# A change to a kernel

A Trainium2 kernel in raw Bass. Each change is traced through the code before it is run; then its result is given, and at the end why.

## The inputs

From the reference program:

~~~python
kernel_name = 'mk_dlrm_tower_d1_rec_r8_f29b60'
~~~

The reference program's inputs, by name, type and shape:

~~~text
r_dense_features: float32 [2048, 128]
ids: int32 [2048, 26]
tbl_0: float32 [1000, 128]
tbl_1: float32 [125000, 128]
tbl_2: float32 [12500, 128]
tbl_3: float32 [1250, 128]
tbl_4: float32 [12500, 128]
tbl_5: float32 [1000, 128]
tbl_6: float32 [1250, 128]
tbl_7: float32 [1000, 128]
tbl_8: float32 [1000, 128]
tbl_9: float32 [1000, 128]
tbl_10: float32 [12500, 128]
tbl_11: float32 [1000, 128]
tbl_12: float32 [1250, 128]
tbl_13: float32 [1250, 128]
tbl_14: float32 [1250, 128]
tbl_15: float32 [1000, 128]
tbl_16: float32 [1000, 128]
tbl_17: float32 [12500, 128]
tbl_18: float32 [1250, 128]
tbl_19: float32 [1250, 128]
tbl_20: float32 [1000, 128]
tbl_21: float32 [1000, 128]
tbl_22: float32 [1250, 128]
tbl_23: float32 [1000, 128]
tbl_24: float32 [1250, 128]
tbl_25: float32 [12500, 128]
W_top1: float32 [607, 512]
b_top1: float32 [512]
W_top2: float32 [512, 256]
b_top2: float32 [256]
W_top3: float32 [256, 1]
~~~

## The kernel

This version passes the check below. Lines that stand in the diff are not repeated here, as marked.

~~~python
from contextlib import ExitStack
import numpy as np
import concourse.bass as bass
# ... lines 4 to 9 stand in the diff
P = 128
TABLES = 26
# ... lines 12 to 18 stand in the diff
GATHERED_TABLES = [f for f in range(TABLES) if f not in HOT_TABLES]
GATHERED = len(GATHERED_TABLES)
FEATURES = [0] + [1 + f for f in GATHERED_TABLES + HOT_TABLES]
# ... lines 22 to 27 stand in the diff
TILES = GROUP // P
SLOTS = 2 * TILES
HALF = N // 2
UNITS = HALF + 1
CHUNKS = 3
UNIT_P = UNITS * N // CHUNKS
H1, H2 = 512, 256
H1_CHUNKS, H2_CHUNKS = H1 // P, H2 // P
BLOCK = 4
BLOCK_COLS = BLOCK * N
TILE_BLOCKS = P // BLOCK
GROUP_BLOCKS = GROUP // BLOCK
BANK_BLOCKS = 512 // BLOCK_COLS
ROUND_BLOCKS = BANK_BLOCKS
TILE_ROUNDS = TILE_BLOCKS // ROUND_BLOCKS
ROUNDS = TILES * TILE_ROUNDS
PER_BANK = 4
TILE_BANKS = -(-HOT_FEATURE // PER_BANK)
# ... lines 46 to 59 stand in the diff
    with ctx:
        def sb(name, shape, dtype):
            return ctx.enter_context(nc.sbuf_tensor(name, shape, dtype))
        def ps(name, shape):
            return ctx.enter_context(nc.psum_tensor(name, shape, F32))
        def sem(name):
            return ctx.enter_context(nc.semaphore(name))
# ... lines 67 to 105 stand in the diff
        hot_ids_loaded = sem("hot_ids_loaded")
        selector_ready = sem("selector_ready")
        hot_ids_ready = sem("hot_ids_ready")
        one_hot_ready = sem("one_hot_ready")
# ... lines 110 to 130 stand in the diff
            return [f for f in features(u) if f > 0]
        def gram_slot(i):
            return gram_ps[:, i % 2, 0:BANK_BLOCKS * BLOCK_COLS].rearrange("p (q s m) -> p q s m", s=BLOCK, m=N)
        def unit_slot(buf, s, r, first, last):
            at = units[32 * s:32 * s + 32, buf, first:last, r * ROUND_BLOCKS:(r + 1) * ROUND_BLOCKS]
            return at.rearrange("p k q -> p q k")
        block = ctx.enter_context(nc.Block())
        @block.sync
        def _(sp):
            def load_ids(t, slot):
                sp.dma_start(ids_sb[:, slot, :], ids[bass.ds(t * P, P), :]).then_inc(ids_loaded[slot], 16)
# ... lines 142 to 175 stand in the diff
            load_hot_table(0)
            load_hot_table(1)
            for slot in range(1, SLOTS):
                load_ids(slot, slot)
            for t2 in range(TILES):
                load_dense(t2, t2)
# ... lines 182 to 209 stand in the diff
                        pool.wait_ge(transposed, TILE_BANKS * (SLOTS * i + slot - TILES) + u + 1)
                        pool.sem_inc(gathers_begun, 1)
                    for f in gathers(u):
                        table = GATHERED_TABLES[f - 1]
                        nc.gpsimd.indirect_dma_start(
                            rows[:, t2, f, :], None, tables[table],
                            bass.IndirectOffsetOnAxis(ids_sb[:, slot, table:table + 1], 0)).then_inc(gathered[t2][u], 16)
            pool.wait_ge(hot_ids_zeroed, 1)
            nc.gpsimd.dma_start(hot_ids_sb[0:HOT, :], hot_ids).then_inc(hot_ids_loaded, 16)
            for slot in range(SLOTS):
                gather(0, slot, slot < TILES)
            with pool.Fori(1, TILE_COUNT // SLOTS) as i:
                for slot in range(SLOTS):
# ... lines 223 to 258 stand in the diff
                for t2 in range(TILES):
                    for step, n in [(x[0], int(x[1:])) for x in steps[t2]]:
                        if step == "G":
# ... lines 262 to 298 stand in the diff
                for s in range(BLOCK):
                    rows_taken = late_sb[32 * s:32 * s + 32, None, :].to_broadcast([32, BANK_BLOCKS, HALF])
# ... lines 301 to 348 stand in the diff
            group(GROUPS - 1, 1, LAST_STEPS)
        @block.tensor
        def _(pe):
            def transposes(g, buf, t2, u, first=False):
                use = t2 * TILE_BANKS + u
                if u == 0:
# ... lines 355 to 388 stand in the diff
                slot = buf * TILES + t2
                for i in range(ROUND_BLOCKS):
                    b = n * ROUND_BLOCKS + i
                    last = nc.tensor.matmul(gram_ps[:, r % 2, i * BLOCK_COLS:(i + 1) * BLOCK_COLS],
                                            embed_t[:, slot, b * BLOCK:(b + 1) * BLOCK, :],
                                            embed_t[:, slot, b * BLOCK:(b + 1) * BLOCK, 0:N],
                                            start=True, stop=True)
                last.then_inc(gram_ready, 1)
# ... lines 397 to 421 stand in the diff
                    for step, n in [(x[0], int(x[1:])) for x in steps[t2]]:
                        if step == "G":
                            gram(g, buf, t2, n, first)
                        elif step == "Q":
                            transposes(*next_tile(g, buf, t2), n)
# ... lines 427 to 433 stand in the diff
            pe.wait_ge(selector_ready, 1)
            pe.wait_ge(hot_ids_loaded, 16)
# ... lines 436 to 454 stand in the diff
        return P + i * N - i * (i + 1) // 2 + (j - i - 1)
    seen, rows = set(), -np.ones((N, UNITS), int)
    for k in range(UNITS):
        for n in range(N):
            m = k - 1 if k and k <= n < k + HALF else HALF + k
            row = pair(FEATURES[n], FEATURES[m]) if n != m else -1
            if row not in seen | {-1}:
                seen.add(row)
                rows[n, k] = row
    assert len(seen) == N * (N - 1) // 2
    return rows.reshape(-1)
def by_partition(x):
    return np.ascontiguousarray(x.reshape(-1, P).T)
def kernel(**inputs):
    import concourse.bacc as bacc
    from concourse.bass_utils import run_bass_kernel_spmd
    a = {name: np.asarray(x) for name, x in inputs.items()}
    pairs = P + N * (N - 1) // 2
    w1 = a["W_top1"]
    where = unit_rows()
    w1_units = np.zeros((UNITS * N, H1), w1.dtype)
    w1_units[where >= 0] = w1[where[where >= 0]]
    late = np.zeros((BLOCK, 32, HALF), np.int32)
    for k in range(1, UNITS):
        late[:, k:k + HALF, k - 1] = 1
    given = {
        "dense": a["r_dense_features"], "ids": a["ids"], "hot_ids": np.ascontiguousarray(a["ids"].T[HOT_TABLES]),
        "row_numbers": np.arange(HOT_ROWS, dtype=np.float32).reshape(HOT_P, HOT_STEPS),
        **{f"table{f}": a[f"tbl_{f}"] for f in range(TABLES)},
        "w1_dense": np.ascontiguousarray(w1[0:P]), "w1_again": np.ascontiguousarray(w1[pairs:]), "w1_units": w1_units,
        "b1": by_partition(a["b_top1"]), "w2": a["W_top2"], "b2": by_partition(a["b_top2"]), "w3": by_partition(a["W_top3"]),
        "identity": np.eye(P, dtype=np.float32), "late_rows": late.reshape(P, HALF),
    }
    nc = bacc.Bacc("TRN2", target_bir_lowering=False, num_devices=1)
    aps = {n: nc.dram_tensor(n, x.shape, mybir.dt.from_np(x.dtype), kind="ExternalInput").ap() for n, x in given.items()}
    y = nc.dram_tensor("y", (B, 1), F32, kind="ExternalOutput").ap()
    bounce = nc.dram_tensor("bounce", (UNITS * N, GROUP), F32, kind="Internal").ap()
    tables = [aps.pop(f"table{f}") for f in range(TABLES)]
    dlrm_tower(nc, tables=tables, bounce=bounce, y=y, **aps)
    result = run_bass_kernel_spmd(nc, [given], core_ids=[0])
    return result.results[0]["y"]
~~~

## The check

Each version is built for the chip and then run in the instruction-level simulator with its race detector on. The run must end, and the outputs must be finite and agree with the reference within bounds. A version can fail by a data race, a semaphore race, a deadlock, NaN or inf, wrong values, a read of memory that it has not written, or a refusal by the build. The simulator fills memory that was never written with NaN and refuses most reads of bytes that still belong to an earlier tile.

## Change 1, to the kernel above

~~~diff
--- before.py
+++ after.py
@@ -4,6 +4,7 @@
 from concourse import mybir
 F32 = mybir.dt.float32
 F32R = mybir.dt.float32r
+F16 = mybir.dt.float16
 I32 = mybir.dt.int32
 ALU = mybir.AluOpType
 ACT = mybir.ActivationFunctionType
@@ -12,7 +13,7 @@
 N = TABLES + 1
 B = 2048
 HOT_ROWS = 1000
-HOT = 7
+HOT = 8
 ROWS = [1000, 125000, 12500, 1250, 12500, 1000, 1250, 1000, 1000, 1000, 12500, 1000, 1250, 1250, 1250, 1000, 1000,
         12500, 1250, 1250, 1000, 1000, 1250, 1000, 1250, 12500]
 HOT_TABLES = [f for f in range(TABLES) if ROWS[f] == HOT_ROWS][:HOT]
@@ -22,6 +23,8 @@
 HOT_FEATURE = 1 + GATHERED
 HOT_P = 125
 HOT_STEPS = HOT_ROWS // HOT_P
+HALF_STEPS = HOT_STEPS // 2
+LOOKUPS = 2 * HOT
 TILE_COUNT = B // P
 GROUP = 256
 GROUPS = B // GROUP
@@ -46,14 +49,14 @@
 TRANSPOSE_USES = TILES * TILE_BANKS
 MLP_USES = H1_CHUNKS + H2_CHUNKS + 1
 STEPS = [
-    "B0 G0 Q0 G1 Q1 H0 G2 Q2 H1 G3 M0 G4 M1 Q3 M2 G5 M3 H2 M4 G6 M5 Q4 G7 M6".split(),
-    "G0 Q0 H3 G1 Q1 G2 H4 Q2 G3 G4 H5 Q3 G5 G6 Q4 G7 H6".split(),
+    "B0 G0 H0 Q0 G1 H1 G2 Q1 H2 G3 H3 Q2 G4 H4 S0 Q3 W0 G5 H5 W1 M0 G6 W2 M1 G7 M2 Q4 M3 H6 M4 M5".split(),
+    "G0 M6 H7 G1 Q0 H8 G2 H9 Q1 G3 H10 G4 H11 Q2 G5 H12 W3 Q3 G6 H13 W4 H14 G7 Q4 H15".split(),
 ]
 LAST_STEPS = [
-    "G0 G1 G2 G3 G4 G5 M0 G6 M1 G7 M2 M3 Q0 M4 Q1 M5 Q2 M6 Q3 Q4".split(),
+    "G0 G1 G2 G3 G4 G5 G6 G7 S0 M0 M1 M2 M3 Q0 M4 Q1 M5 Q2 M6 Q3 Q4".split(),
     "G0 G1 G2 G3 G4 G5 G6 G7".split(),
 ]
-FIRST_STEPS = "H0 H1 Q0 H2 Q1 H3 Q2 H4 Q3 H5 Q4 H6".split()
+FIRST_STEPS = "H0 H1 H2 Q0 H3 H4 H5 Q1 H6 H7 H8 Q2 H9 H10 H11 Q3 H12 H13 Q4 H14 H15".split()
 WIDE = 32
 def dlrm_tower(nc, dense, ids, hot_ids, row_numbers, tables, w1_dense, w1_again, w1_units, b1, w2, b2, w3, identity, late_rows, bounce, y):
     ctx = ExitStack()
@@ -67,39 +70,53 @@
         identity_sb = sb("identity_sb", [P, P], F32)
         late_sb = sb("late_sb", [P, HALF], I32)
         w1d_sb = sb("w1d_sb", [P, H1], F32)
-        w1u_sb = sb("w1u_sb", [UNIT_P, CHUNKS, H1], F32)
-        w2_sb = sb("w2_sb", [P, H1_CHUNKS, H2], F32)
+        w1u_hi = sb("w1u_hi", [UNIT_P, CHUNKS, H1], F32R)
+        w1u_lo = sb("w1u_lo", [UNIT_P, CHUNKS, H1], F32R)
+        w2_hi = sb("w2_hi", [P, H1_CHUNKS, H2], F32R)
+        w2_lo = sb("w2_lo", [P, H1_CHUNKS, H2], F32R)
         w3_sb = sb("w3_sb", [P, H2_CHUNKS], F32)
         b1_sb = sb("b1_sb", [P, H1_CHUNKS], F32)
         b2_sb = sb("b2_sb", [P, H2_CHUNKS], F32)
         ids_sb = sb("ids_sb", [P, SLOTS, TABLES], I32)
         rows = sb("rows", [P, TILES, HOT_FEATURE, P], F32)
-        hot_ids_sb = sb("hot_ids_sb", [P, B], F32R)
-        selector = sb("selector", [P, HOT, HOT_P], F32R)
+        hot_ids_sb = sb("hot_ids_sb", [P, B], F16)
+        selector = sb("selector", [P, HOT], F16)
         row_numbers_sb = sb("row_numbers_sb", [HOT_P, HOT_STEPS], F32)
         table_hi = sb("table_hi", [HOT_P, HOT, HOT_STEPS, P], F32R)
         table_lo = sb("table_lo", [HOT_P, HOT, HOT_STEPS, P], F32R)
-        one_hot = sb("one_hot", [HOT_P, 2, HOT_STEPS, GROUP], F32R)
+        one_hot = sb("one_hot", [HOT_P, 2, HALF_STEPS, GROUP], F32R)
         embed_t = sb("embed_t", [P, SLOTS, P, WIDE], F32)
         units = sb("units", [P, 2, UNITS, GROUP_BLOCKS], F32)
-        packed = sb("packed", [UNIT_P, CHUNKS, GROUP], F32)
-        hidden1 = sb("hidden1", [P, H1_CHUNKS, GROUP], F32)
-        hidden2 = sb("hidden2", [P, H2_CHUNKS, GROUP], F32)
-        y_sb = sb("y_sb", [1, 2, GROUP], F32)
-        raw_tables = [units[0:HOT_P].rearrange("p a k q -> p (a k q)")[:, 0:HOT_STEPS * P].rearrange("p (j d) -> p j d", d=P),
-                      hidden1[0:HOT_P].rearrange("p c b -> p (c b)").rearrange("p (j d) -> p j d", d=P)]
-        w1a_sb = hidden2[:, :, :].rearrange("p c b -> p (c b)")
+        packed_hi = sb("packed_hi", [UNIT_P, CHUNKS, GROUP], F32R)
+        packed_lo = sb("packed_lo", [UNIT_P, CHUNKS, GROUP], F32R)
+        hidden1_hi = sb("hidden1_hi", [P, H1_CHUNKS, GROUP], F32R)
+        hidden1_lo = sb("hidden1_lo", [P, H1_CHUNKS, GROUP], F32R)
+        scratch = sb("scratch", [P, 4, GROUP], F32)
+        y_sb = sb("y_sb", [P, TILE_COUNT], F32)
+        packed_raw = scratch[0:UNIT_P, 0:CHUNKS, :]
+        hidden1_raw = scratch[:, 0:2, :]
+        hidden2 = scratch[:, 2:4, :]
+        y_rows = scratch[0:TILE_COUNT, 0, 0:P]
+        raw_tables = []
+        for k in range(HOT):
+            place = embed_t[0:HOT_P, TILES:SLOTS].rearrange("p t b f -> p (t b f)")
+            at = place[:, k * HOT_STEPS * P:(k + 1) * HOT_STEPS * P]
+            raw_tables.append(at.rearrange("p (j d) -> p j d", d=P))
+        landing = [scratch[:, 0:2, :].rearrange("p c b -> p (c b)"), scratch[:, 2:4, :].rearrange("p c b -> p (c b)"),
+                   units[:, 1].rearrange("p k q -> p (k q)")[:, 0:H1]]
+        w1a_sb = landing[2]
         transpose_ps = ps("transpose_ps", [P, 2, PER_BANK, P])
         gram_ps = ps("gram_ps", [P, 2, 512])
         hot_ids_ps = ps("hot_ids_ps", [P, 512])
         hot_ps = ps("hot_ps", [P, 512])
         mlp_ps = ps("mlp_ps", [P, 2, 512])
         weights_loaded = sem("weights_loaded")
+        pieces_loaded = sem("pieces_loaded")
         const_loaded = sem("const_loaded")
         ids_loaded = [sem(f"ids_loaded{i}") for i in range(SLOTS)]
         gathered = [[sem(f"gathered{i}_{u}") for u in range(TILE_BANKS)] for i in range(TILES)]
         dense_loaded = [sem(f"dense_loaded{i}") for i in range(TILES)]
-        raw_loaded = [sem(f"raw_loaded{i}") for i in range(2)]
+        raw_loaded = [sem(f"raw_loaded{k}") for k in range(HOT)]
         hi_split = sem("hi_split")
         lo_split = sem("lo_split")
         hot_ids_zeroed = sem("hot_ids_zeroed")
@@ -110,21 +127,26 @@
         hot_ready = sem("hot_ready")
         hot_copied = sem("hot_copied")
         padding_zeroed = sem("padding_zeroed")
+        weights_hi = sem("weights_hi")
+        weights_lo = sem("weights_lo")
         w1_summed = sem("w1_summed")
         gathers_begun = sem("gathers_begun")
         rounds_begun = sem("rounds_begun")
-        stores_begun = sem("stores_begun")
         transposed = sem("transposed")
-        embed_even = sem("embed_even")
-        embed_odd = sem("embed_odd")
+        embed_copied = sem("embed_copied")
         gram_ready = sem("gram_ready")
         late_copied = sem("late_copied")
         early_copied = sem("early_copied")
         units_stored = sem("units_stored")
         units_packed = sem("units_packed")
+        units_hi = sem("units_hi")
+        units_lo = sem("units_lo")
+        hidden1_split = sem("hidden1_split")
         mlp_ready = sem("mlp_ready")
         mlp_copied = sem("mlp_copied")
         y_stored = sem("y_stored")
+        pieces = [(landing[c][0:UNIT_P], w1u_hi[:, c, :], w1u_lo[:, c, :]) for c in range(CHUNKS)]
+        pieces.append((scratch[:, :, :], w2_hi[:, :, :], w2_lo[:, :, :]))
         def features(u):
             return range(PER_BANK * u, min(HOT_FEATURE, PER_BANK * (u + 1)))
         def gathers(u):
@@ -142,34 +164,23 @@
             def load_dense(t, t2):
                 sp.dma_start(rows[:, t2, 0, :], dense[bass.ds(t * P, P), :]).then_inc(dense_loaded[t2], 16)
             def load_hot_table(k):
-                if k >= 2:
-                    sp.wait_ge(lo_split, k - 1)
-                sp.dma_start(raw_tables[k % 2], tables[HOT_TABLES[k]].rearrange("(p j) d -> p j d", p=HOT_P)).then_inc(
-                    raw_loaded[k % 2], 16)
+                sp.dma_start(raw_tables[k], tables[HOT_TABLES[k]].rearrange("(p j) d -> p j d", p=HOT_P)).then_inc(
+                    raw_loaded[k], 16)
             def pack(g, buf):
                 sp.wait_ge(early_copied, ROUNDS * (g + 1))
                 for s in range(BLOCK):
                     sp.dma_start(bounce.rearrange("(n k) (s q) -> s n k q", n=N, s=BLOCK)[s],
                                  units[32 * s:32 * s + N, buf, :, :]).then_inc(units_stored, 16)
                 sp.wait_ge(units_stored, 16 * BLOCK * (g + 1))
-                sp.dma_start(packed[:, :, :], bounce.rearrange("(p c) b -> p c b", c=CHUNKS)).then_inc(units_packed, 16)
-            def store_y(g, buf):
-                sp.wait_ge(mlp_copied, MLP_USES * (g + 1) + 1)
-                sp.dma_start(y[bass.ds(g * GROUP, GROUP), :].rearrange("(a b) c -> a (b c)", a=1),
-                             y_sb[0:1, buf, :]).then_inc(y_stored, 16)
-            def group(g, buf, loads=(True, True), stores=True, stored=True):
+                sp.dma_start(packed_raw, bounce.rearrange("(p c) b -> p c b", c=CHUNKS)).then_inc(units_packed, 16)
+            def group(g, buf, loads=(True, True)):
                 for t2 in range(TILES):
                     if loads[0]:
                         sp.wait_ge(transposed, TRANSPOSE_USES * g + TILE_BANKS * (t2 + 1))
                         load_dense(TILES * (g + 1) + t2, t2)
                     if loads[1]:
                         load_ids(TILES * (g + 2) + t2, buf * TILES + t2)
-                if stored:
-                    sp.wait_ge(y_stored, 16 * (g - 1))
-                    sp.sem_inc(stores_begun, 1)
                 pack(g, buf)
-                if stores:
-                    store_y(g - 1, 1 - buf)
             load_ids(0, 0)
             sp.dma_start(identity_sb[:, :], identity).then_inc(const_loaded, 16)
             sp.dma_start(row_numbers_sb[:, :], row_numbers).then_inc(const_loaded, 16)
@@ -182,28 +193,29 @@
             sp.dma_start(late_sb[:, :], late_rows).then_inc(const_loaded, 16)
             for k in range(2, HOT):
                 load_hot_table(k)
+            for c in range(CHUNKS):
+                sp.dma_start(pieces[c][0], w1_units.rearrange("(p c) h -> c p h", c=CHUNKS)[c]).then_inc(pieces_loaded, 16)
             sp.dma_start(w1d_sb[:, :], w1_dense).then_inc(weights_loaded, 16)
-            sp.dma_start(w1a_sb, w1_again).then_inc(weights_loaded, 16)
-            sp.dma_start(w1u_sb[:, :, :], w1_units.rearrange("(p c) h -> p c h", c=CHUNKS)).then_inc(weights_loaded, 16)
             sp.dma_start(b1_sb[:, :], b1).then_inc(weights_loaded, 16)
-            sp.dma_start(w2_sb[:, :, :], w2.rearrange("(c p) h -> p c h", p=P)).then_inc(weights_loaded, 16)
             sp.dma_start(b2_sb[:, :], b2).then_inc(weights_loaded, 16)
             sp.dma_start(w3_sb[:, :], w3).then_inc(weights_loaded, 16)
-            group(0, 0, stores=False, stored=False)
-            group(1, 1, stored=False)
-            with sp.Fori(1, GROUPS // 2 - 1) as i:
+            sp.wait_ge(weights_lo, CHUNKS)
+            sp.dma_start(scratch[:, :, :], w2.rearrange("(c p) h -> p c h", p=P)).then_inc(weights_loaded, 16)
+            sp.dma_start(w1a_sb, w1_again).then_inc(weights_loaded, 16)
+            with sp.Fori(0, GROUPS // 2 - 1) as i:
                 group(2 * i, 0)
                 group(2 * i + 1, 1)
             group(GROUPS - 2, 0, loads=(True, False))
             group(GROUPS - 1, 1, loads=(False, False))
-            store_y(GROUPS - 1, 1)
-            sp.wait_ge(y_stored, 16 * GROUPS)
+            sp.wait_ge(mlp_copied, MLP_USES * GROUPS + 2)
+            sp.dma_start(y.rearrange("(t p) c -> t (p c)", p=P), y_rows).then_inc(y_stored, 16)
+            sp.wait_ge(y_stored, 16)
         @block.gpsimd
         def _(pool):
-            def gather(i, slot, first, between=None):
+            def gather(i, slot, first):
                 t2 = slot % TILES
                 pool.wait_ge(ids_loaded[slot], 16 * (i + 1))
-                if first is False and slot >= 0:
+                if not first:
                     pool.sem_inc(gathers_begun, 1)
                 for u in range(TILE_BANKS):
                     if not first:
@@ -223,36 +235,39 @@
                     gather(i, slot, False)
         def next_tile(g, buf, t2):
             return (g, buf, 1) if t2 == 0 else (g + 1, 1 - buf, 0)
-        def copy_transposes(copy, t2, u, buf):
-            f = features(u)
-            bank = (t2 * TILE_BANKS + u) % 2
-            out = embed_t[:, buf * TILES + t2, :, f[0]:f[-1] + 1].rearrange("p b n -> p n b")
-            return copy(out, transpose_ps[:, bank, 0:len(f), :])
         @block.scalar
         def _(act):
             def embed_copy(g, buf, t2, u):
                 use = t2 * TILE_BANKS + u
-                if use % 2 == 0:
-                    act.wait_ge(transposed, TRANSPOSE_USES * g + use + 1)
-                    copy_transposes(nc.scalar.copy, t2, u, buf).then_inc(embed_even, 1)
+                act.wait_ge(transposed, TRANSPOSE_USES * g + use + 1)
+                f = features(u)
+                out = embed_t[:, buf * TILES + t2, :, f[0]:f[-1] + 1].rearrange("p b n -> p n b")
+                nc.scalar.copy(out, transpose_ps[:, use % 2, 0:len(f), :]).then_inc(embed_copied, 1)
             def mlp_copy(g, buf, m):
                 act.wait_ge(mlp_ready, MLP_USES * g + m + 1)
                 src = mlp_ps[:, m % 2, 0:GROUP]
                 if m < H1_CHUNKS:
-                    nc.scalar.activation(hidden1[:, m, :], src, ACT.Relu, bias=b1_sb[:, m:m + 1]).then_inc(mlp_copied, 1)
+                    if m >= 2:
+                        act.wait_ge(hidden1_split, H1_CHUNKS * g + m - 1)
+                    nc.scalar.activation(hidden1_raw[:, m % 2, :], src, ACT.Relu, bias=b1_sb[:, m:m + 1])
+                    nc.scalar.activation(hidden1_hi[:, m, :], src, ACT.Relu, bias=b1_sb[:, m:m + 1]).then_inc(mlp_copied, 1)
                 elif m < H1_CHUNKS + H2_CHUNKS:
                     c = m - H1_CHUNKS
-                    nc.scalar.activation(hidden2[:, c, :], src, ACT.Relu, bias=b2_sb[:, c:c + 1]).then_inc(mlp_copied, 1)
+                    nc.scalar.activation(hidden2[:, c, :].rearrange("p (q s) -> p s q", s=BLOCK),
+                                         src.rearrange("p (s q) -> p s q", s=BLOCK),
+                                         ACT.Relu, bias=b2_sb[:, c:c + 1]).then_inc(mlp_copied, 1)
                 else:
-                    out = y_sb[0:1, buf, :].rearrange("p (q s) -> p s q", s=BLOCK)
-                    nc.scalar.copy(out, src[0:1, :].rearrange("p (s q) -> p s q", s=BLOCK)).then_inc(mlp_copied, 1)
+                    nc.scalar.copy(y_sb[:, bass.ds(g * TILES, TILES)], src[:, 0:TILES]).then_inc(mlp_copied, 1)
+            def units_upper(g):
+                act.wait_ge(units_packed, 16 * (g + 1))
+                nc.scalar.copy(packed_hi[:, :, :], packed_raw).then_inc(units_hi, 1)
             def late_columns(g, buf, r):
                 act.wait_ge(gram_ready, ROUNDS * g + r + 1)
                 for s in range(BLOCK):
                     last = nc.scalar.copy(unit_slot(buf, s, r, 0, UNITS), gram_slot(r)[32 * s:32 * s + 32, :, s, HALF:N])
                 last.then_inc(late_copied, 1)
             def hot_copy(g, k, buf):
-                act.wait_ge(hot_ready, HOT * g + k + 1)
+                act.wait_ge(hot_ready, LOOKUPS * g + 2 * (k + 1))
                 out = embed_t[:, buf * TILES:(buf + 1) * TILES, :, HOT_FEATURE + k]
                 nc.scalar.copy(out, hot_ps[:, 0:GROUP].rearrange("p (t b) -> p t b", t=TILES)).then_inc(hot_copied, 1)
             def group(g, buf, steps, mlp_before=True):
@@ -262,37 +277,45 @@
                             late_columns(g, buf, t2 * TILE_ROUNDS + n)
                         elif step == "Q":
                             embed_copy(*next_tile(g, buf, t2), n)
-                        elif step == "H":
-                            hot_copy(g + 1, n, 1 - buf)
+                        elif step == "H" and n % 2 == 1:
+                            hot_copy(g + 1, n // 2, 1 - buf)
+                        elif step == "S" and mlp_before:
+                            units_upper(g - 1)
                         elif step == "M" and mlp_before:
                             mlp_copy(g - 1, 1 - buf, n)
+                        elif step == "W" and not mlp_before and n < len(pieces):
+                            weights_upper(n)
             act.sem_inc(mlp_copied, 1)
             def split_hi(k):
-                act.wait_ge(raw_loaded[k % 2], 16 * (k // 2 + 1))
-                nc.scalar.copy(table_hi[:, k], raw_tables[k % 2]).then_inc(hi_split, 1)
+                act.wait_ge(raw_loaded[k], 16)
+                nc.scalar.copy(table_hi[:, k], raw_tables[k]).then_inc(hi_split, 1)
+            def weights_upper(n):
+                if n < CHUNKS:
+                    act.wait_ge(pieces_loaded, 16 * CHUNKS)
+                else:
+                    act.wait_ge(weights_loaded, 16 * 6)
+                loaded, hi, _ = pieces[n]
+                nc.scalar.copy(hi, loaded).then_inc(weights_hi, 1)
             split_hi(0)
             for step, n in [(x[0], int(x[1:])) for x in FIRST_STEPS]:
-                if step == "H":
-                    if n + 1 < HOT:
-                        split_hi(n + 1)
-                    hot_copy(0, n, 0)
-                else:
+                if step == "H" and n % 2 == 0 and n // 2 + 1 < HOT:
+                    split_hi(n // 2 + 1)
+                elif step == "H" and n % 2 == 1:
+                    hot_copy(0, n // 2, 0)
+                elif step == "Q":
                     embed_copy(0, 0, 0, n)
             group(0, 0, STEPS, False)
-            act.wait_ge(weights_loaded, 16 * 7)
             with act.Fori(0, GROUPS // 2 - 1) as i:
                 group(2 * i + 1, 1, STEPS)
                 group(2 * i + 2, 0, STEPS)
             group(GROUPS - 1, 1, LAST_STEPS)
+            units_upper(GROUPS - 1)
             for m in range(MLP_USES):
                 mlp_copy(GROUPS - 1, 1, m)
+            act.wait_ge(mlp_ready, MLP_USES * GROUPS + 1)
+            nc.scalar.copy(y_rows, mlp_ps[0:TILE_COUNT, 1, 0:P]).then_inc(mlp_copied, 1)
         @block.vector
         def _(dve):
-            def embed_copy(g, buf, t2, u):
-                use = t2 * TILE_BANKS + u
-                if use % 2 == 1:
-                    dve.wait_ge(transposed, TRANSPOSE_USES * g + use + 1)
-                    copy_transposes(nc.vector.tensor_copy, t2, u, buf).then_inc(embed_odd, 1)
             def early_columns(g, buf, r):
                 dve.wait_ge(late_copied, ROUNDS * g + r + 1)
                 dve.sem_inc(rounds_begun, 1)
@@ -301,48 +324,60 @@
                     last = nc.vector.copy_predicated(unit_slot(buf, s, r, 1, UNITS), rows_taken,
                                                      gram_slot(r)[32 * s:32 * s + 32, :, s, 0:HALF])
                 last.then_inc(early_copied, 1)
-            def make_one_hot(g, k, buf, first=False):
-                i = HOT * g + k
+            def make_one_hot(g, n, first=False):
+                k, half = n // 2, n % 2
                 if not first:
-                    dve.wait_ge(hot_ready, i - 1)
-                dve.wait_ge(hot_ids_ready, i + 1)
-                ids_over = hot_ids_ps[0:HOT_P, None, 0:GROUP].to_broadcast([HOT_P, HOT_STEPS, GROUP])
-                numbers_over = row_numbers_sb[:, :, None].to_broadcast([HOT_P, HOT_STEPS, GROUP])
-                nc.vector.tensor_tensor(one_hot[:, (HOT * buf + k) % 2], ids_over, numbers_over, ALU.is_equal).then_inc(
-                    one_hot_ready, 1)
+                    dve.wait_ge(hot_ready, LOOKUPS * g + n - 1)
+                if half == 0:
+                    dve.wait_ge(hot_ids_ready, HOT * g + k + 1)
+                steps = slice(half * HALF_STEPS, (half + 1) * HALF_STEPS)
+                ids_over = hot_ids_ps[0:HOT_P, None, 0:GROUP].to_broadcast([HOT_P, HALF_STEPS, GROUP])
+                numbers_over = row_numbers_sb[:, steps, None].to_broadcast([HOT_P, HALF_STEPS, GROUP])
+                nc.vector.tensor_tensor(one_hot[:, half], ids_over, numbers_over, ALU.is_equal).then_inc(one_hot_ready, 1)
+            def lower(whole, hi, lo):
+                return nc.vector.tensor_tensor(lo, whole, hi.bitcast(F32), ALU.subtract)
             def split_lo(k):
                 dve.wait_ge(hi_split, k + 1)
-                nc.vector.tensor_tensor(table_lo[:, k], raw_tables[k % 2], table_hi[:, k].bitcast(F32),
-                                        ALU.subtract).then_inc(lo_split, 1)
-            def group(g, buf, steps):
+                lower(raw_tables[k], table_hi[:, k], table_lo[:, k]).then_inc(lo_split, 1)
+            def units_lower(g):
+                dve.wait_ge(units_hi, g + 1)
+                lower(packed_raw, packed_hi[:, :, :], packed_lo[:, :, :]).then_inc(units_lo, 1)
+            def hidden1_lower(g, m):
+                dve.wait_ge(mlp_copied, MLP_USES * g + m + 2)
+                lower(hidden1_raw[:, m % 2, :], hidden1_hi[:, m, :], hidden1_lo[:, m, :]).then_inc(hidden1_split, 1)
+            def group(g, buf, steps, mlp_before=True):
                 for t2 in range(TILES):
                     for step, n in [(x[0], int(x[1:])) for x in steps[t2]]:
                         if step == "G":
                             early_columns(g, buf, t2 * TILE_ROUNDS + n)
-                        elif step == "Q":
-                            embed_copy(*next_tile(g, buf, t2), n)
                         elif step == "B":
-                            make_one_hot(g + 1, 0, 1 - buf)
-                        elif step == "H" and n + 1 < HOT:
-                            make_one_hot(g + 1, n + 1, 1 - buf)
-            nc.vector.memset(hot_ids_sb[:, :].bitcast(F32), 0.0).then_inc(hot_ids_zeroed, 1)
+                            make_one_hot(g + 1, 0)
+                        elif step == "H" and n + 1 < LOOKUPS:
+                            make_one_hot(g + 1, n + 1)
+                        elif step == "S" and mlp_before:
+                            units_lower(g - 1)
+                        elif step == "M" and mlp_before and n < H1_CHUNKS:
+                            hidden1_lower(g - 1, n)
+                        elif step == "W" and not mlp_before and n < len(pieces):
+                            dve.wait_ge(weights_hi, n + 1)
+                            lower(*pieces[n]).then_inc(weights_lo, 1)
+                        elif step == "W" and not mlp_before and n == len(pieces):
+                            dve.wait_ge(weights_loaded, 16 * 6)
+                            nc.vector.tensor_tensor(w1d_sb[:, :], w1d_sb[:, :], w1a_sb, ALU.add).then_inc(w1_summed, 1)
+            nc.vector.memset(hot_ids_sb[:, :], 0.0).then_inc(hot_ids_zeroed, 1)
             dve.wait_ge(const_loaded, 16 * 3)
-            nc.vector.tensor_copy(selector[:, :, :], identity_sb[:, 0:HOT, None].to_broadcast([P, HOT, HOT_P])).then_inc(
-                selector_ready, 1)
-            make_one_hot(0, 0, 0, True)
+            nc.vector.tensor_copy(selector[:, :], identity_sb[:, 0:HOT]).then_inc(selector_ready, 1)
+            make_one_hot(0, 0, first=True)
             split_lo(0)
             for step, n in [(x[0], int(x[1:])) for x in FIRST_STEPS]:
-                if step == "H" and n + 1 < HOT:
-                    make_one_hot(0, n + 1, 0, n == 0)
-                    split_lo(n + 1)
-                elif step == "Q":
-                    embed_copy(0, 0, 0, n)
+                if step == "H" and n + 1 < LOOKUPS:
+                    make_one_hot(0, n + 1, first=n == 0)
+                if step == "H" and n % 2 == 0 and n // 2 + 1 < HOT:
+                    split_lo(n // 2 + 1)
             for slot in range(SLOTS):
                 last = nc.vector.memset(embed_t[:, slot, :, N:WIDE], 0.0)
             last.then_inc(padding_zeroed, 1)
-            group(0, 0, STEPS)
-            dve.wait_ge(weights_loaded, 16 * 7)
-            nc.vector.tensor_tensor(w1d_sb[:, :], w1d_sb[:, :], w1a_sb, ALU.add).then_inc(w1_summed, 1)
+            group(0, 0, STEPS, False)
             with dve.Fori(0, GROUPS // 2 - 1) as i:
                 group(2 * i + 1, 1, STEPS)
                 group(2 * i + 2, 0, STEPS)
@@ -355,34 +390,35 @@
                     pe.wait_ge(dense_loaded[t2], 16 * (g + 1))
                 pe.wait_ge(gathered[t2][u], 16 * len(gathers(u)) * (g + 1))
                 if not (first and use < 2):
-                    pe.wait_ge((embed_even, embed_odd)[use % 2], TRANSPOSE_USES // 2 * g + use // 2)
+                    pe.wait_ge(embed_copied, TRANSPOSE_USES * g + use - 1)
                 for i, f in enumerate(features(u)):
                     last = nc.tensor.transpose(transpose_ps[:, use % 2, i, :], rows[:, t2, f, :], identity_sb[:, :])
                 last.then_inc(transposed, 1)
             def broadcast_ids(g, k):
-                nc.tensor.matmul(hot_ids_ps[0:HOT_P, 0:GROUP], selector[:, k, :], hot_ids_sb[:, bass.ds(g * GROUP, GROUP)],
+                nc.tensor.matmul(hot_ids_ps[0:HOT_P, 0:GROUP], selector[:, k:k + 1].to_broadcast([P, HOT_P]),
+                                 hot_ids_sb[:, bass.ds(g * GROUP, GROUP)],
                                  start=True, stop=True).then_inc(hot_ids_ready, 1)
-            def look_up(g, k, buf, first=False):
-                i = HOT * g + k
-                pe.wait_ge(one_hot_ready, i + 1)
-                if k + 1 < HOT:
+            def look_up(g, n, first=False):
+                k, half = n // 2, n % 2
+                pe.wait_ge(one_hot_ready, LOOKUPS * g + n + 1)
+                if half == 1 and k + 1 < HOT:
                     broadcast_ids(g, k + 1)
-                if first:
+                if half == 0 and first:
                     pe.wait_ge(lo_split, k + 1)
-                if not (first and k == 0):
-                    pe.wait_ge(hot_copied, i)
-                parts = [(table, j) for j in range(HOT_STEPS) for table in (table_hi, table_lo)]
-                for table, j in parts:
-                    last = nc.tensor.matmul(hot_ps[:, 0:GROUP], table[:, k, j, :], one_hot[:, (HOT * buf + k) % 2, j, :],
-                                            start=(j == 0 and table is table_hi),
-                                            stop=(j == HOT_STEPS - 1 and table is table_lo))
+                if half == 0 and not (first and k == 0):
+                    pe.wait_ge(hot_copied, HOT * g + k)
+                for j in range(HALF_STEPS):
+                    step = half * HALF_STEPS + j
+                    for table in (table_hi, table_lo):
+                        last = nc.tensor.matmul(hot_ps[:, 0:GROUP], table[:, k, step, :], one_hot[:, half, j, :],
+                                                start=(step == 0 and table is table_hi),
+                                                stop=(step == HOT_STEPS - 1 and table is table_lo))
                 last.then_inc(hot_ready, 1)
             def gram(g, buf, t2, n, first):
                 r = t2 * TILE_ROUNDS + n
                 if n == 0:
                     done = (t2 + 1) * TILE_BANKS
-                    pe.wait_ge(embed_even, TRANSPOSE_USES // 2 * g + (done + 1) // 2)
-                    pe.wait_ge(embed_odd, TRANSPOSE_USES // 2 * g + done // 2)
+                    pe.wait_ge(embed_copied, TRANSPOSE_USES * g + done)
                     pe.wait_ge(hot_copied, HOT * (g + 1))
                 if not (first and r < 2):
                     pe.wait_ge(early_copied, ROUNDS * g + r - 1)
@@ -397,25 +433,34 @@
             def dense_columns(buf):
                 whole = embed_t[:, buf * TILES:(buf + 1) * TILES, :, 0]
                 return whole.rearrange("p t (q s) -> p s t q", s=BLOCK)
+            def three_products(out, w, x, start, stop):
+                nc.tensor.matmul(out, w[0], x[0], start=start, stop=False)
+                nc.tensor.matmul(out, w[0], x[1], start=False, stop=False)
+                return nc.tensor.matmul(out, w[1], x[0], start=False, stop=stop)
             def mlp(g, buf, m):
                 out = mlp_ps[:, m % 2, 0:GROUP]
-                need = {H1_CHUNKS: H1_CHUNKS, H1_CHUNKS + H2_CHUNKS: H1_CHUNKS + H2_CHUNKS}.get(m, max(m - 1, 0))
+                need = H1_CHUNKS + H2_CHUNKS if m == H1_CHUNKS + H2_CHUNKS else max(m - 1, 0)
                 pe.wait_ge(mlp_copied, MLP_USES * g + need + 1)
                 if m < H1_CHUNKS:
                     h = slice(m * P, (m + 1) * P)
                     nc.tensor.matmul(out, w1d_sb[:, h], dense_columns(buf), start=True, stop=False)
                     if m == 0:
-                        pe.wait_ge(units_packed, 16 * (g + 1))
+                        pe.wait_ge(units_lo, g + 1)
                     for c in range(CHUNKS):
-                        last = nc.tensor.matmul(out, w1u_sb[:, c, h], packed[:, c, :], start=False, stop=(c == CHUNKS - 1))
+                        last = three_products(out, (w1u_hi[:, c, h], w1u_lo[:, c, h]),
+                                              (packed_hi[:, c, :], packed_lo[:, c, :]), False, c == CHUNKS - 1)
                 elif m < H1_CHUNKS + H2_CHUNKS:
+                    if m == H1_CHUNKS:
+                        pe.wait_ge(hidden1_split, H1_CHUNKS * (g + 1))
                     h = slice((m - H1_CHUNKS) * P, (m - H1_CHUNKS + 1) * P)
                     for c in range(H1_CHUNKS):
-                        last = nc.tensor.matmul(out, w2_sb[:, c, h], hidden1[:, c, :], start=(c == 0), stop=(c == H1_CHUNKS - 1))
+                        last = three_products(out, (w2_hi[:, c, h], w2_lo[:, c, h]),
+                                              (hidden1_hi[:, c, :], hidden1_lo[:, c, :]), c == 0, c == H1_CHUNKS - 1)
                 else:
-                    for c in range(H2_CHUNKS):
-                        last = nc.tensor.matmul(out[0:1, :], w3_sb[:, c:c + 1], hidden2[:, c, :],
-                                                start=(c == 0), stop=(c == H2_CHUNKS - 1))
+                    for t in range(TILES):
+                        for c in range(H2_CHUNKS):
+                            last = nc.tensor.matmul(out[:, t:t + 1], hidden2[:, c, t * P:(t + 1) * P], w3_sb[:, c:c + 1],
+                                                    start=(c == 0), stop=(c == H2_CHUNKS - 1))
                 last.then_inc(mlp_ready, 1)
             def group(g, buf, steps, first=False):
                 for t2 in range(TILES):
@@ -427,7 +472,7 @@
                         elif step == "B":
                             broadcast_ids(g + 1, 0)
                         elif step == "H":
-                            look_up(g + 1, n, 1 - buf)
+                            look_up(g + 1, n)
                         elif step == "M" and not first:
                             mlp(g - 1, 1 - buf, n)
             pe.wait_ge(const_loaded, 16 * 3)
@@ -436,19 +481,22 @@
             broadcast_ids(0, 0)
             for step, n in [(x[0], int(x[1:])) for x in FIRST_STEPS]:
                 if step == "H":
-                    look_up(0, n, 0, first=True)
+                    look_up(0, n, first=True)
                 else:
                     transposes(0, 0, 0, n, first=True)
             pe.wait_ge(padding_zeroed, 1)
             group(0, 0, STEPS, first=True)
             pe.wait_ge(w1_summed, 1)
-            pe.wait_ge(weights_loaded, 16 * 7)
+            pe.wait_ge(weights_loaded, 16 * 6)
+            pe.wait_ge(weights_lo, len(pieces))
             with pe.Fori(0, GROUPS // 2 - 1) as i:
                 group(2 * i + 1, 1, STEPS)
                 group(2 * i + 2, 0, STEPS)
             group(GROUPS - 1, 1, LAST_STEPS)
             for m in range(MLP_USES):
                 mlp(GROUPS - 1, 1, m)
+            pe.wait_ge(mlp_copied, MLP_USES * GROUPS + 1)
+            nc.tensor.transpose(mlp_ps[0:TILE_COUNT, 1, 0:P], y_sb[:, :], identity_sb[:, :]).then_inc(mlp_ready, 1)
 def unit_rows():
     def pair(i, j):
         i, j = min(i, j), max(i, j)
~~~

### Trace

1. Hunks in order.
- Constants: F16; HOT 7 to 8; HALF_STEPS = 4; LOOKUPS = 16; new step strings.
- Buffers: hi/lo F32R pairs for w1u, w2, packed, hidden1; `scratch`; `y_sb` [128,16]; F16 `hot_ids_sb` and `selector`; `one_hot` halved; raw tables placed in `embed_t` slots 2 and 3; `landing` in scratch and `units` buffer 1.
- Semaphores: `embed_copied` replaces even/odd; new `pieces_loaded`, `weights_hi/lo`, `units_hi/lo`, `hidden1_split`.
- SP: eight raw loads at once, pieces, one final y store.
- Pool: signature only. ACT: all embed copies, splits, y copy. DVE: lower parts. PE: half lookups, three products, y in columns, final transpose.

2. Constants. ROWS equal to 1000 occur at indices 0, 5, 7, 8, 9, 11, 15, 16, 20, 21, 23, so eight exist. GATHERED = 18, HOT_FEATURE = 19, TILE_BANKS = 5, TRANSPOSE_USES = 10, MLP_USES = 7. N = 27, HALF = 13, UNITS = 14, UNIT_P = 126. TILE_BLOCKS = 32, BLOCK_COLS = 108, BANK_BLOCKS = 4, TILE_ROUNDS = 8, ROUNDS = 16. Each STEPS pair has G0..G7, Q0..Q4, H0..H15, M0..M6 and W0..W4. Q in tile 0 precedes tile 1 of the same group, as before.

3. SBUF, bytes per partition: identity 512, late 52, w1d 2048, w1u pair 12288, w2 pair 8192, rows 2·19·512 = 19456, hot_ids 4096, table pair 2·8·8·512 = 65536, one_hot 2·4·1024 = 8192, embed_t 4·128·32·4 = 65536, units 2·14·64·4 = 7168, packed pair 6144, hidden1 pair 8192, scratch 4096, ids 416, small ones about 150. The sum is about 212074. The limit is about 208 KiB = 212992, so the total must be closed in bytes: 512+52+2048 = 2612; +12288 = 14900; +8192 = 23092; +19456 = 42548; +4096 = 46644; +65536 = 112180; +8192 = 120372; +65536 = 185908; +7168 = 193076; +6144 = 199220; +8192 = 207412; +4096 = 211508; ids 211924; w3 8, b1 16, b2 8, selector 16, row_numbers 32, y_sb 64 give 212068. About 924 bytes remain; alignment over roughly 24 buffers of 32 bytes adds little. Lines 60 to 66 outside are printed; other unseen buffers between hunks are none, since that hunk is contiguous. It fits narrowly by this figure.

4. PSUM: transpose 2 banks, gram 2, hot_ids 1, hot 1, mlp 2: eight, unchanged.

5. Raw tables. Each takes 8·128·4 = 4096 bytes; eight take 32768, exactly slots 2 and 3 (2·16384). Who first overwrites them? DVE's padding memset follows every `split_lo` on DVE and touches columns 27..31 of slots 2, 3. ACT's last read is `split_hi(7)` at H14 in FIRST_STEPS? n//2+1 < 8 gives n = 12, k = 7. DVE's `split_lo(7)` waits `hi_split` 8, so the memset follows ACT's reads. ACT's first write to slot 2 is H1 in tile 0, which writes column 19 of slots 2 and 3; the `embed_copy` for group 1, Q in tile 1 of group 0, comes after it. H1 waits `hot_ready` 16+2; PE's look_up(1,·) follows `pe.wait_ge(padding_zeroed, 1)`. That chain covers DVE's reads. Memset against ACT's copy: also ordered by padding_zeroed through PE.
   Q in tile 0 writes slot 1 for group 0, next_tile (0,0,1). Its padding is disjoint columns, and its bytes are not raw.

6. FIRST_STEPS on three engines. ACT: split_hi(0); H0: split_hi(1); H1: hot_copy(0) awaits hot_ready 2. PE H0: one_hot_ready 1, lo_split 1; H1: one_hot_ready 2, broadcast(0,1). DVE: make(0), split_lo(0), H0: make(1) with first=True, split_lo(1); H1: make(2) waits hot_ready 1 and hot_ids_ready 2. PE H1 needs one_hot_ready 2, met. Does broadcast(0,1) overwrite `hot_ids_ps` while DVE reads? It waits one_hot_ready 2k+2, which both halves have passed. DVE H2: make(3), waits hot_ready 2; split_lo(2) waits hi_split 3 from ACT H2, after hot_copy(0), which needs hot_ready 2. No cycle. `make(n)` overwrites one_hot[half], last used by lookup n-2, waiting hot_ready n-1. Correct. In later groups g, H15 has no make; B0 makes (g+1,0), waiting hot_ready 16(g+1)-1, which covers lookup 14 of the prior group, the last user of half 0.
   PE `B0` broadcast(g+1,0) overwrites ids last read by make 15, which lookup 15 awaited. Good.

7. `hot_ids_sb` is F16 and filled by `nc.gpsimd.dma_start(hot_ids_sb[0:HOT, :], hot_ids)` from int32: a cast, on the gpsimd queue, where the Trainium skill allows casts. Ids below 1000 are exact in fp16. Selector is identity cast; both matmul operands fp16. The stationary operand `selector[:, k:k + 1].to_broadcast([P, HOT_P])` has step 0, count 125. The skill limits FWL to column steps from -1023 to 1024 and 128 columns; step 0 breaks no stated rule. Rows 8..127 of ids are zero by memset, awaited via `hot_ids_zeroed`.

8. Lookup accumulation. Start at step 0 with hi, stop at step 7 with lo, across two halves. Between the halves only other banks are written by PE. `hot_ps` is read after hot_ready 2(k+1), and the next start waits `hot_copied` HOT·g+k. Correct. Exact one-hot with hi + lo gives near fp32.

9. embed_copied: use waits for count 10g+use-1, freeing bank use%2. ACT order equals PE's use order. First case `first and use < 2` skips. Gram at n == 0 waits 10g+5(t2+1) and hot_copied 8(g+1). hot_copy(g+1) writes slots 1-buf, last read by gram g-1 and `dense_columns` of mlp(g-1) M0..M3.

10. That needs a check: mlp(g-1, 1-buf) reads `embed_t[:, (1-buf) slots, :, 0]` in M0..M3 during group g tile 0, at M3 before H6, while embed_copy for (g+1, 1-buf) tile 0, feature 0, comes with Q0 in tile 1. M3 precedes tile 1 on PE; the transposes issue after M3, complete in order, and ACT waits them. hot_copy writes other columns. Gram g-1 completed before group g's lookups in PE order. Closed. In LAST_STEPS no Q writes.

11. DVE/ACT/PE M order. mlp(m) waits `mlp_copied` 7g+max(m-1,0)+1, and 7g+7 for m = 6; initial +1 from ACT's sem_inc. mlp_copy(m) for m = 2 and 3 waits hidden1_split 4g+m-1, DVE's lower(m-2) after mlp_copied 7g+m. Fine. M2 on ACT waits hidden1_split 4g+1: DVE reaches M0 in the same step order, with its prior steps G0..G6 needing late_copied. DVE's M0 comes just after H5 (make 6), and ACT's `M0` before G6. No cycle. Hidden1 activations: raw then hi; the increment sits on the second. ScalarE is strict FIFO, but raw's completion before hi's increment is not spelled out; in-order completion on one engine is the customary reading of a FIFO engine.
   Does M6 in tile 1 sit before Q0 on PE? It reads hidden2 after mlp_copied 7g+7, set by M5, fine.

12. Scratch sharing. packed_raw occupies scratch 0..2, hidden1_raw 0..1, hidden2 2..3. DMA pack(g) writes packed_raw after `early_copied` 16(g+1) and units_stored. Are earlier readers done? hidden2 of mlp(g-1) is read by PE at M6 in group g tile 1, after G0, before G1. early_copied 16(g+1) needs gram G7 tile 1, on PE after M6; PE completes in order. hidden1_raw of g-1 read by DVE M3 in tile 0, before the last early_columns on DVE. packed_raw for g-1 read by S0 in tile 0. So the DMA is ordered. hidden1_raw writing over packed_raw: mlp_copy(0) waits mlp_ready from M0, which waited `units_lo` g+1, hence DVE and ACT finished. hidden2 writes slot 2 after that. Closed.

13. Startup landing. Pieces c=0,1 in scratch 0:2, 2:4; c=2 in units[:,1] first 512 columns of 896; UNIT_P rows. W0..W2 on ACT, DVE. Then SP waits `weights_lo` 3, loads w2 to scratch, w1a to units buffer 1 (landing[2]). weights_loaded: w1d, b1, b2, w3, w2, w1a = 6. ACT W3 waits 96, in tile 1. SP issues those before group(0), so pack(0) is behind. pack(0) writes packed_raw over w2 after early_copied 16: DVE's W3 lies before G6 in tile 1, so DVE has read; ACT was awaited by weights_hi. units buffer 1 is written by late_columns of group 1; W4 on DVE reads w1a in group 0 before G7; ACT's group 1 waits gram_ready, and PE waits w1_summed before group 1. Closed.
   Deadlock test: SP blocks on weights_lo 3 before `group(0)`, whose load_dense for group 1 and load_ids for group 2 come later. In group 0 tile 1 Q's are for group 1 tile 0, needing dense_loaded 32. W2 precedes them in tile 0; group 0 tile 1's own dense and ids were loaded at start. W2 needs nothing from SP after. No cycle.

14. `sp.Fori(0, ...)` now covers groups 0..5; the loads for group(g) use ids for tile 2(g+2)+t2, up to 15 at g = 5; group 6 loads dense only. load_ids overwrites slot buf·2+t2 for g after waiting `transposed` 10g+5(t2+1), which implies its gathers had landed and read ids. Good. The previous peeling existed for y stores alone.

15. `y` path. Matmul `out[:, t:t + 1]` uses hidden2 [128,128] stationary and w3 [128,1] moving, plain F32. hidden2 was stored with "p (q s) -> p s q", restoring sample order 4q+s; GROUP columns are ordered s·64+q, where q spans both tiles' blocks, so tile t takes samples t·128... consistent. Two groups in one bank each with start: t=0 completes before t=1's start clears bits; data stay. `nc.scalar.copy(y_sb[:, ds(2g,2)])`. Final transpose: PE waits mlp_copied 50; ACT waits mlp_ready 50; then SP waits 51 = 7·8+2... MLP_USES·GROUPS + 2 = 58; PE's is 57, ACT's 57. The counts 50 were wrong: with 8 groups, 56 copies plus the initial one give 57, and the last copy gives 58. They match. y_rows is scratch[0:16,0,0:128], not in conflict with hidden2.

16. F32R rules: fp32r matmul operands must be produced rounded. packed, hidden1, w2, w1u are all F32R tensors written by ACT or DVE. The first product w1d with dense_columns is F32 in the same group, mixed per instruction only. DVE `lower` has both inputs in SBUF starting at partition 0, and landing views too, so no quadrant mismatch. Three-product error omits lo·lo, small.

17. The race detector on `mlp_copied` for hidden1: DVE waits 7g+m+2, met only by copy m. On `pieces_loaded` the wait is for all 48; `weights_loaded` for all 96. `y_sb` reading across ACT to PE is by count. The raw activation and the DVE read rest on ScalarE FIFO completion; late_columns uses the same single trailing increment for several copies. Same-engine WAW for hidden1_raw is separated by hidden1_split.
   `units_hi` covers PE's reads of packed_hi via units_lo. ACT overwriting packed_hi for g: earlier readers mlp(g-1) M3 on PE must be done; ACT's S0 comes after `units_packed`, which follows early_copied of later grams. Closed. hidden1_hi(m) overwritten in g+1 after M5 of g: mlp_ready order covers it; hidden1_lo likewise.

18. Weighing: no fault has been found. The tightest points are the SBUF total, about 0.9 KiB under the quoted figure, and scratch reuse, closed by `pe.wait_ge(units_lo, g + 1)` together with `sp.wait_ge(early_copied, ROUNDS * (g + 1))`. A residual risk is the broadcast stationary operand. The forecast is a pass.

Verdict before the run: it passes the check (chance of passing: 71 in 100).

### Result

The version failed with a data race.

~~~text
RaceCondition: Single-core race (core 0)
WRITE(embed_t) without proper synchronization with prior op READ(embed_t) which is DVE instruction #24, but this WRITE is only synchronized with DVE instructions through #23.
Prior Instruction I-1631 : DVE TensorTensor wait:S[hi_split]>=8 out=[dt.float32r@table_lo_set+7168:[[8192, 125], [1, 1024]]] in=[dt.float32@embed_t_set+15360:[[16384, 125], [1, 1024]], dt.float32@table_hi_set+7168:[[8192, 125], [1, 1024]]] op=AluOpType.subtract  update:S[lo_split]++1
Current Instruction I-1640 : DVE Memset out=[dt.float32@embed_t_set+12315:[[16384, 128], [32, 128], [1, 5]]] mode=Const constant=0  update:S[padding_zeroed]++1
~~~

## Trying a fix

Both instructions named are on DVE. I-1631, DVE instruction #24, is `split_lo(7)`: it reads raw table 7 at `embed_t_set+15360`, 1024 elements, and raises `lo_split` to 8. I-1640 is the padding memset of slot 3. Slots hold 4096 elements, so 12315 = 3·4096 + 27, and its columns 27 to 31 recur every 32 elements through 15360 to 16383. The write is ordered only through #23. No wait stands between the last `split_lo` and the memsets; queue order does not finish the read. Placing `raw_tables` in `embed_t` slots 2 and 3 set this off. The repair must order all eight reads before the memsets: a DVE wait for `lo_split` at HOT, once before the loop, covers both slots. Other reused places printed are ordered through another engine's semaphore.

~~~diff
--- before.py
+++ after.py
@@ -375,4 +375,5 @@
                 if step == "H" and n % 2 == 0 and n // 2 + 1 < HOT:
                     split_lo(n // 2 + 1)
+            dve.wait_ge(lo_split, HOT)
             for slot in range(SLOTS):
                 last = nc.vector.memset(embed_t[:, slot, :, N:WIDE], 0.0)
~~~

The eight `split_lo` calls are the only increments of `lo_split`, so count 8 means every raw table has been read, and ACT's reads are covered through `hi_split`. All eight precede the wait in DVE's program, so it adds no cycle; `padding_zeroed` merely follows it. The added risk is small. What remains is a fault hidden behind this early stop, in the scratch reuse, the broadcast selector or the final transpose of `y_sb`; their counts close on recount. Chance of passing: 82 in 100.

The patched version deadlocked.

~~~text
DeadlockException: Deadlock detected!
simulate(): machine quiescent with 44 timeline(s) still parked — deadlock:
  core 0 I-1557: parked on SemWait { wait: SyncWait { sync_type: semaphore, id: 152, ant_name: Some("mlp_ready"), wait_mode: sem_ge_imm, wait_value: Some(50), wait_reg: None }, receive_overhead_ns: 8 }
  core 0 I-1558: parked on DeviceAcquire { device: Engine { engine: Activation, component: WAIT_STAGE }, role: OTHER, parts: DeviceParts { mask: 65535, mode: 0 } }
  core 0 I-1560: parked on DeviceAcquire { device: Engine { engine: Activation, component: WAIT_STAGE }, role: OTHER, parts: DeviceParts { mask: 65535, mode: 0 } }
  core 0 I-1561: parked on DeviceAcquire { device: Engine { engine: Activation, component: WAIT_STAGE }, role: OTHER, parts: DeviceParts { mask: 65535, mode: 0 } }
[cut]
~~~

### A second try, on top of the first

The first fault is gone: no race is reported and the run reaches the last group. Another fault that it hid now shows. The message, cut after four waits, has ACT parked on `mlp_ready` at 50 = 7·7 + 0 + 1, `mlp_copy(7, 0)`. On PE, `mlp(7, 1, 0)` raises that count only after `units_lo` at 8. `units_lower` runs at step S for group g-1, so through `LAST_STEPS` DVE reaches only group 6 and `units_lo` stops at 7. ACT and PE have a tail for group 7, and DVE ends at `group(GROUPS - 1, 1, LAST_STEPS)`. The change gave DVE this work without a tail. The same slip holds for `hidden1_lower`: `hidden1_split` stops at 28, while ACT needs 29 and 30 and PE 32. One DVE tail must supply all five calls.

~~~diff
--- before.py
+++ after.py
@@ -384,4 +384,7 @@
                 group(2 * i + 2, 0, STEPS)
             group(GROUPS - 1, 1, LAST_STEPS)
+            units_lower(GROUPS - 1)
+            for m in range(H1_CHUNKS):
+                hidden1_lower(GROUPS - 1, m)
         @block.tensor
         def _(pe):
~~~

`units_lo` now reaches 8 and `hidden1_split` 32, the last counts awaited. DVE waits for `mlp_copied` 51 to 54, which copies 0 to 3 supply; copies 2 and 3 wait for splits 29 and 30, made after copies 0 and 1, so no cycle arises. `y_rows` overwrites scratch only after PE has seen 32 splits. The remaining risk is a value error or a race in the final transpose, reached for the first time. Chance of passing: 88 in 100.

The patched version passed the check.

The last run confirms that both hunks together pass; the patched version was not run on a chip. The second hunk was never tested alone. The first hunk only satisfies the checker's ordering rule; the second supplies increments that the program lacked. Neither gives up any part of the change, though the memsets of slots 0 and 1 also wait. "No wait stands between" is false: `make_one_hot` 14 and 15 wait, without covering `split_lo(7)`. "queue order does not finish the read" holds only as the checker's rule. "their counts close on recount" failed: `mlp_copied` could not reach 57.

## Why change 1 failed

The checker does not take program order on DVE as ordering a write after a read there. In the kernel before the change, `raw_tables` lay in `units` and `hidden1`, which this memset does not touch.

The waits that stood in between fall one lookup short. The last belongs to `make_one_hot(0, 15)`: `hot_ready` 14. Lookup 13 raises that count after waiting for `one_hot_ready` 14, which proves `make_one_hot(0, 13)`, the instruction before the split. PE waits for `lo_split` 8 only in lookup 14, whose count of 15 DVE does not await.

The Trainium skill calls VectorE's queue strict FIFO and measures one intervening DVE op as removing a stale read-after-write. Two one-hot ops stand between here.

The second fault has its own rule: a wait for a count that the program does not issue is never met. Before the change, `mlp` waited for `units_packed`, which SP raises for the last group too, and needed no split on DVE.

On a chip. Only the checker objects to this; by the code and the pages no harm to the result on a chip follows (not run).

The trace in hindsight. Step 5 went wrong. It saw the overlap and closed it with "DVE's padding memset follows every `split_lo` on DVE", taking program order on DVE for an order that the checker accepts. Following `hot_ready` 14 back to `one_hot_ready` 14 would have shown that split 7 was uncovered. Its `hi_split` argument covers ACT's reads only.

Step 11 traced a middle group and missed the tail. Counting `pe.wait_ge(units_lo, g + 1)` for the last group against DVE's calls would have shown the deadlock of the second run, which the race had hidden. The patched version supplies that tail and passes.

Step 18's "no fault has been found" therefore fails twice. Step 15's mistaken count of 50 was corrected there to 57 and 58.

Three slips did not decide the result. Step 10's "In LAST_STEPS no Q writes" is false: Q0 to Q4 in its tile 0 copy tile 1 of the last group into slot 3, which `mlp(g - 1)` does not read there. Step 11's "G0..G6" before M0 on DVE should be G0 to G5. Step 1's "signature only" passes over the rewritten condition in `gather`, whose effect is the same.

To carry over. When a scratch view moves into a buffer that the same engine later overwrites, trace the overwriter's last wait back to the exact reading instruction, as this checker does not accept program order on DVE. When per-group work is deferred into the next group, also count the last group's increments on every engine.
